# A change to a kernel

A Trainium2 kernel in raw Bass. Each change is traced through the code before it is run; then its result is given, and at the end why.

## The inputs

From the reference program:

~~~python
kernel_name = 'mk_gnn_preln_d4_gnn_r8_a6dd3f'
~~~

The reference program's inputs, by name, type and shape:

~~~text
x: float32 [6250, 64]
src: int32 [200000]
dst: int32 [200000]
edge_attr_16: float32 [200000, 16]
edge_attr_32: float32 [200000, 32]
L0_gnn_W_msg: float32 [2, 144, 128]
L0_gnn_b_msg: float32 [2, 128]
L0_gnn_W_ih: float32 [2, 192, 128]
L0_gnn_W_hh: float32 [2, 192, 64]
L0_gnn_b_ih: float32 [2, 192]
L0_gnn_b_hh: float32 [2, 192]
L1_gnn_W1: float32 [64, 128]
L1_gnn_b1: float32 [128]
L1_gnn_W2: float32 [128, 64]
L1_gnn_b2: float32 [64]
L2_gnn_W_l: float32 [64, 64]
L2_gnn_b_l: float32 [64]
L2_gnn_W_r: float32 [64, 64]
L2_gnn_W_e: float32 [16, 64]
L2_gnn_b_e: float32 [64]
L3_gnn_W1: float32 [64, 160]
L3_gnn_b1: float32 [64]
L3_gnn_W2: float32 [64, 64]
L3_gnn_b2: float32 [64]
L3_gnn_w_ih: float32 [192, 64]
L3_gnn_w_hh: float32 [192, 64]
L3_gnn_b_ih: float32 [192]
L3_gnn_b_hh: float32 [192]
~~~

## The kernel

This version passes the check below. Parts that the changes do not touch are left out, as marked.

~~~python
import concourse.bass as bass
from concourse import mybir
from contextlib import ExitStack
P = 128
N = 6250
E = 200000
H = 64
F16, F32 = 16, 32
NT = -(-N // P)
TB = 4
NB = -(-NT // TB)
NTP = NB * TB
CH = -(-E // P)
CHE = CH + 12
CHP = 13 * P
PAD_DST = 8191
GC = 6
TH = 3
GMAX = (CH + GC) * 171 >> 10
NG = -(-CH // GC)
# ... lines 21 to 23 left out
PAD_C = NG * GC
NV = NG - 1 + NT
VW = 316
SLOT = 64
VB = VW // 4 - 1
GL = NG + 3
FAR = 4096.0
SC = 6
# ... lines 32 to 38 left out
WT = P // DW
NW = NT * WT
# ... lines 41 to 45 left out
GF = 4
GS = GF + 2
NTQ = (NT + 3) // 4
CHB = CH + 5
DENSE = 4
ONES_F = 0x42600000
SHIFTED_F = 0x42000000
GWMAX = -(-(CH + GW) // GW)
# ... lines 54 to 61 stand in the diff
f8 = mybir.dt.float8e4
i32 = mybir.dt.int32
i16 = mybir.dt.int16
# ... lines 65 to 67 left out
AX = mybir.AxisListType.X
ds = bass.ds
def gnn(nc, D, out):
    with ExitStack() as ctx:
        def sb(name, shape, dt=f32):
            return ctx.enter_context(nc.sbuf_tensor(name, shape, dt))
        def ps(name, shape):
            return ctx.enter_context(nc.psum_tensor(name, shape, f32))
        def sem(name):
            return ctx.enter_context(nc.semaphore(name))
        arena = sb("arena", [P, CHE * E16W])
# ... lines 79 to 86 left out
        amat_w = [part(TC // 4) for _ in range(4)]
        amat = [a.bitcast(f8).rearrange("p (s d) -> p s d", d=P) for a in amat_w]
# ... lines 89 to 97 stand in the diff
        aux_s = part3(NTP, E16W)
# ... lines 99 to 114 stand in the diff
        keys = late[:, :].bitcast(f16).rearrange("p (c a) -> p c a", a=2)
        tile_tab = sb("tile_tab", [1, NT + 1, 8], i32)
        win_tab = x_flat[0:1, 0:2 * NW].bitcast(i32).rearrange("o (t q a w) -> o t q a w", q=1, a=2, w=WT)
        flag = sb("flag", [1, 4], i32)
# ... lines 119 to 125 left out
        ones_c = sb("ones_c", [P, 1])
        zrow_h = sb("zrow_h", [1, WC], bf16)
        W = {k: sb("sb_" + k, list(a.shape)) for k, a in D.items() if k[0] == "w"}
        scr = sb("scr", [P, 3 * CHP])
        hsp = [a.bitcast(bf16).rearrange("p (t f) -> p t f", f=3 * H) for a in (scr[:, 0:NT * 3 * H // 2], hsp_odd)]
# ... lines 131 to 135 left out
        lohi = sb("lohi", [P, 8])
        stat_w = sb("stat_w", [P, 2 * NW])
        VR = 4
        parts_end = VR * 3 * SC * E16W
        eparts_w = scr[:, 0:parts_end]
# ... lines 141 to 147 stand in the diff
        onehot_at = 2 * H
# ... lines 149 to 152 left out
        idx_st = stat_w[:, idx_at:idx_at + GC].bitcast(i32)
        ge_visit = stat_w[:, 0:VW // 2].bitcast(bf16)
# ... lines 155 to 161 stand in the diff
        rowi = scr[0:1, 6 * P:10 * P].bitcast(i32).rearrange("o (a p) -> o a p", p=P)
        cand = sb("cand", [P, TB, H])
        dif = sb("dif", [P, TB, H])
        cand_flat = cand[:, :, :].rearrange("p t f -> p (t f)")
# ... lines 166 to 183 left out
        oh_hi_i = [a.bitcast(i32).rearrange("p (j s k) -> p j s k", j=GW, k=2) for a in hi_words]
        oh_hi = [a.bitcast(f8).rearrange("p (j c) -> p j c", j=GW) for a in hi_words]
# ... lines 186 to 191 stand in the diff
        dsel = dst_word[:, :, 0].bitcast(i32)
        bound_words = [a[:, k * (NW // 2):(k + 1) * (NW // 2)] for a, n in ((scr, 8), (stat_w, 4), (late, 4)) for k in range(n)]
# ... lines 194 to 249 left out
        ps_flat = ps_all[:, :, :].rearrange("p b c -> p (b c)")
        ps_sums = ps_flat[:, 0:NT * SLOT].rearrange("p (t c) -> p t c", c=SLOT)[:, :, 0:3 * E16W]
# ... lines 252 to 254 left out
        ps_m = ps_back[:, 1, :]
        ps_acc = ps_back[:, 2, :]
        ps_z = [ps_zz[:, 0, :], ps_zz[:, 1, :]]
# ... lines 258 to 260 left out
        ps_pq = ps_acc[:, :].rearrange("p (n f) -> p n f", f=2 * H)
# ... lines 262 to 271 stand in the diff
        s_cum = sem("s_cum")
# ... lines 273 to 279 left out
        s_zero = sem("s_zero")
        s_bnd = sem("s_bnd")
        s_bndf = sem("s_bndf")
        s_tab = sem("s_tab")
        s_wsem = sem("s_wsem")
        s_keys = sem("s_keys")
        s_woh = [sem(f"s_woh{i}") for i in range(GS)]
        s_win = sem("s_win")
        s_winf = [sem(f"s_winf{i}") for i in range(GF)]
        s_at = [sem("s_at0"), sem("s_at1")]
        s_ast = [sem("s_ast0"), sem("s_ast1")]
        s_atf = [sem("s_atf0"), sem("s_atf1")]
        s_build = sem("s_build")
        s_al = [sem(f"s_al{j}") for j in range(4)]
        s_alf = [sem(f"s_alf{j}") for j in range(4)]
        s_or = sem("s_or")
        s_d = sem("s_d")
        s_df = sem("s_df")
        s_sp1 = sem("s_sp1")
        s_sp2 = sem("s_sp2")
        s_hsp = sem("s_hsp")
        s_flag1 = sem("s_flag1")
        s_flag = sem("s_flag")
        s_v = sem("s_v")
        s_pool = sem("s_pool")
        s_sq = sem("s_sq")
        s_sqd = sem("s_sqd")
        s_oh = sem("s_oh")
        s_ohT = sem("s_ohT")
        s_seg = [sem(f"s_seg{b}") for b in range(TH)]
# ... lines 310 to 316 left out
        s_hrdy = sem("s_hrdy")
        s_tw = sem("s_tw")
        s_twd = sem("s_twd")
        s_idx = sem("s_idx")
        s_g = [sem(f"s_g{j}") for j in range(GC)]
        s_gf = [sem(f"s_gf{b}") for b in range(TH)]
        s_acc = sem("s_acc")
        s_accf = sem("s_accf")
# ... lines 325 to 338 left out
        s_y = sem("s_y")
# ... lines 340 to 346 stand in the diff
        s_tp = sem("s_tp")
        s_stgf = sem("s_stgf")
        s_uT = sem("s_uT")
        s_hT = sem("s_hT")
# ... lines 351 to 353 left out
        s_gtf = sem("s_gtf")
        s_rz = sem("s_rz")
        s_rzf = sem("s_rzf")
# ... lines 357 to 360 left out
        s_qf = sem("s_qf")
# ... lines 362 to 367 left out
        def bc(ap2, n):
            return ap2.unsqueeze(2).broadcast_to([ap2.shape[0], ap2.shape[1], n])
        def first_chunk(eng, lo, g, size=GC, last=CH + GC - 1):
# ... lines 371 to 404 left out
        def load_range(eng, t, which=(0, 1)):
# ... lines 406 to 417 left out
        SPLIT = [(0, 13), (13, 26), (26, 39), (39, NT)]
# ... lines 419 to 422 left out
        def _(sp):
            sp.dma_start(dst_cm, D["dst_lin"].rearrange("(p k) -> p k", p=P)).then_inc(s_dst, 16)
            sp.dma_start(dst_i[:, :], D["dstT"]).then_inc(s_edge, 16)
            sp.dma_start(src_i[:, :], D["srcT"]).then_inc(s_edge, 16)
            sp.wait_ge(s_mm, 1)
            sp.sem_inc(s_mm, -1)
# ... lines 429 to 449 stand in the diff
                sp.wait_ge(s_alf[b], 1)
                sp.sem_inc(s_alf[b], -1)
                sp.dma_start(amat_w[b], a_dram[ds(t, 1), :, :].rearrange("o p c -> p (o c)")).then_inc(s_al[b], 16)
            def dense():
                with sp.Fori(0, NT // 4) as i:
# ... lines 455 to 473 stand in the diff
                    sp.sem_inc(s_hrdy, -1)
                    write_table(k)
                with sp.Else():
                    dense()
                    sp.wait_ge(s_hrdy, 1)
                    sp.sem_inc(s_hrdy, -1)
            rows = ptable.rearrange("(t p) f -> p t f", p=P)
            for t0, t1 in PT_SPLIT:
                sp.wait_ge(s_pt, 1)
                sp.sem_inc(s_pt, -1)
                sp.dma_start(rows[:, t0:t1, :], pair[:, t0:t1, H:]).then_inc(s_tw, 16)
# ... lines 485 to 490 stand in the diff
                else:
                    done = sp.value_load(group_tab[0:1, ds(g - AHEAD, 1)], min_val=1, max_val=NV)
# ... lines 493 to 509 left out
        def _(pool):
# ... lines 511 to 519 stand in the diff
            pool.affine_select(out=ident[:, :], in_=ident[:, :], compare_op=ALU.not_equal, fill=1.0,
# ... lines 521 to 532 left out
            pool.memset(zeros[:, :], 0.0)
# ... lines 534 to 540 stand in the diff
            for n in range(NV):
                pool.wait_ge(s_e2, n + 1)
                pool.tensor_tensor(eparts[:, n % VR, 2, :, :], eparts[:, n % VR, 1, :, :], eparts_h[:, n % VR, 1, :, :],
                                   ALU.subtract).then_inc(s_e3, 1)
# ... lines 545 to 551 left out
            def spread():
                pool.wait_ge(s_twd, 1)
                pool.sem_inc(s_twd, -1)
                with pool.Fori(0, NT) as t:
                    lo, ng = load_range(pool, t)
                    with pool.Fori(0, ng) as g:
                        c = first_chunk(pool, lo, g)
                        for b in range(TH):
                            pool.wait_ge(s_gf[b], 1)
                            pool.sem_inc(s_gf[b], -1)
                            pool.tensor_copy(idx_st[:, 2 * b:2 * b + 2], src_i[:, ds(c + 2 * b, 2)]).then_inc(s_idx, 1)
                            pool.wait_ge(s_idx, 1)
                            pool.sem_inc(s_idx, -1)
                            for j in (2 * b, 2 * b + 1):
                                pool.indirect_dma_start(
                                    gath[:, j, :], None, table,
                                    bass.IndirectOffsetOnAxis(ap=idx_st[:, j:j + 1], axis=0)).then_inc(s_g[j], 16)
# ... lines 569 to 586 left out
            def split_blocks(k):
# ... lines 588 to 590 left out
                t = (NB - 1) * TB
                split_block(to[:, t:NT, :], NT - t)
# ... lines 593 to 598 stand in the diff
                split_blocks(k)
            pool.wait_ge(s_twd, 1)
            pool.sem_inc(s_twd, -1)
            pool.sem_inc(s_free, RING)
            for g in range(NG):
                pool.wait_ge(s_free, 1)
                pool.sem_inc(s_free, -1)
                for j in range(GC):
                    pool.indirect_dma_start(
                        grow[:, g % RING, j, :], None, ptable,
                        bass.IndirectOffsetOnAxis(ap=src_i[:, g * GC + j:g * GC + j + 1], axis=0)).then_inc(s_row[g % RING], 16)
        @block.scalar
        def _(act):
# ... lines 612 to 618 stand in the diff
            def copy_uT(to=uT):
                act.wait_ge(s_tp, 1)
                act.sem_inc(s_tp, -1)
                act.sem_inc(s_stgf, 1)
                act.copy(to[:, :], ps_t[:, :]).then_inc(s_uT, 1)
            def copy_hT(to=hT):
                act.copy(to[:, :], ps_m[0:HX, :]).then_inc(s_hT, 1)
# ... lines 626 to 638 left out
            def gru():
                act.preload_act_table(ACT.Sigmoid)
                def turned(b):
                    copy_uT((uT, uT_odd)[b % 2])
                    copy_hT((hT, hT_odd)[b % 2])
                turned(0)
                turned(1)
                for b in range(NB):
                    sigmoid((ps_g, ps_g_odd)[b % 2])
                    if b + 2 < NB:
                        turned(b + 2)
                    tanh()
            def split(parts, rows, rest, scale=1.0):
                for i in range(len(SPLIT)):
                    t0, t1 = SPLIT[i]
                    if i == 0:
                        act.wait_ge(s_sp1, 1)
                        act.sem_inc(s_sp1, -1)
                    act.activation(parts[:, t0:t1, 0:H], rows[:, t0:t1, :], ACT.Copy, scale=scale).then_inc(s_sp2, 1)
                for p in (1, 2):
# ... lines 659 to 665 stand in the diff
            act.sem_inc(s_tab, -1)
# ... lines 667 to 677 left out
            for k in range(3):
                act.wait_ge(s_wc, 1)
                act.sem_inc(s_wc, -1)
                act.copy(W[f"w_i{k}"][:, :], bank_c[k][:, 256:256 + 3 * H])
                act.copy(W[f"w_h{k}"][:, :], bank_c[k][0:HX, 0:256]).then_inc(s_wcd, 1)
# ... lines 683 to 688 stand in the diff
                                      bias=neg_base[:, t:t + 1])
            def tile_keys(before, b):
                lo, n = load_range(act, before, (6, 7))
                with act.Fori(0, n) as g:
                    c = first_chunk(act, lo, g, RBG * 2 * SC, CH - 1)
                    act.activation(keys[:, ds(c + b * CHP, RBG * 2 * SC), :], bc(lokey[:, ds(c, RBG * 2 * SC)], 2),
                                   ACT.Identity, bias=neg_base[:, ds(before + 1, 1)])
                act.drain().then_inc(s_keys, 1)
# ... lines 697 to 702 stand in the diff
                    act.sem_inc(s_woh[w % GF], 1)
                    act.activation(amat[b][:, :, w * DW:(w + 1) * DW],
                                   bank_w[w % GF][:, 0:WC].rearrange("p (s d) -> p s d", d=DW), ACT.Copy,
                                   scale=1.0 / SCALE, saturate=False).then_inc(s_winf[w % GF], 1)
                act.drain().then_inc(s_at[b], 1)
# ... lines 708 to 712 left out
            with act.Fori(0, NT // 2) as i:
                tile_keys(i * 2, 1)
                build_tile(0)
# ... lines 716 to 732 stand in the diff
                op().then_inc(s_aT, 1)
            def root():
                act.preload_act_table(ACT.Sqrt)
                act.wait_ge(s_sq, 1)
                act.sem_inc(s_sq, -1)
                act.activation(rstd4[:, :], rstd4[:, :], ACT.Sqrt).then_inc(s_sqd, 1)
# ... lines 739 to 774 left out
            def visit(n, m, c):
                act.wait_ge(s_y, 1)
                act.sem_inc(s_y, -1)
# ... lines 778 to 783 stand in the diff
            gru()
        @block.tensor
        def _(pe):
            def zero_acc(stop):
                return pe.matmul(ps_acc[:, 0:3 * H], zrow_h[0:1, 0:P], zrow_h[0:1, 0:3 * H], start=not stop, stop=stop)
            def spread(k):
                total = pe.value_load(tile_tab[0:1, NT:NT + 1, 2], min_val=0, max_val=NT * GMAX)
                first = pe.snap(total * k * big)
                with pe.Fori(0, NT) as t:
                    (ng,) = load_range(pe, t, (1,))
                    before = pe.value_load(tile_tab[0:1, ds(t, 1), 2:3].rearrange("o w a -> o (w a)"), min_val=0, max_val=NT * GMAX)
                    pe.wait_ge(s_accf, 1)
                    pe.sem_inc(s_accf, -1)
                    zero_acc(False)
                    def add(g):
                        landed = pe.snap((first + before + g + 1) * 16)
                        for b in range(TH):
                            pe.wait_ge(s_oh, 1)
                            pe.sem_inc(s_oh, -1)
                            for j in (2 * b, 2 * b + 1):
                                pe.wait_ge(s_g[j], landed)
                                m = pe.matmul(ps_acc[:, 0:3 * H], onehot[:, j, :], gath[:, j, :], start=False, stop=False)
                            m.then_inc(s_seg[b], 1)
                            pe.drain().then_inc(s_gf[b], 1)
                    with pe.Fori(0, ng) as g:
                        add(g)
                    zero_acc(True).then_inc(s_acc, 1)
            def edge_net():
# ... lines 812 to 822 left out
                def seg(m):
                    pe.wait_ge(s_rl, 1)
                    pe.sem_inc(s_rl, -1)
                    for j in range(GC):
                        last = pe.matmul(ps_d[:, m % 2, 0:3 * H], masks[:, m, :, j], msg_h[:, m, j, :, :],
                                         start=j == 0, stop=j == GC - 1)
                    last.then_inc(s_sg, 1)
                def visit(n, m, t):
                    if n is None or n + 2 < NV:
# ... lines 832 to 837 stand in the diff
            def front(u, hh):
                pe.wait_ge(s_stg, 1)
                pe.sem_inc(s_stg, -1)
                if u:
                    for j in range(TB):
                        last = pe.transpose(ps_t[:, j * P:(j + 1) * P], stage[:, j, :], ident[:, :])
                if hh:
                    for j in range(TB):
                        last = pe.transpose(ps_m[0:HX, j * P:(j + 1) * P], hstage[:, j, :], ident[:, :])
# ... lines 847 to 859 left out
            def gru(k):
                front(True, True)
                turned()
                front(True, True)
                for b in range(NB):
                    if b == NB - 1:
                        pe.wait_ge(s_cdd, 1)
                        pe.sem_inc(s_cdd, -1)
                    gate_products(k, b % 2 == 1)
                    if b + 1 < NB:
                        turned()
                    if b + 2 < NB:
                        front(True, True)
            def tile(k, b):
                pe.wait_ge(s_al[b], 16)
                pe.sem_inc(s_al[b], -16)
                pe.wait_ge(s_df, 1)
                pe.sem_inc(s_df, -1)
                for i in range(NT):
                    last = pe.matmul(ps_z[b % 2][:, 0:3 * H], amat[b][:, i, :], hsp[k % 2][:, i, :],
                                     start=(i == 0), stop=(i == NT - 1))
                last.then_inc(s_d, 1)
            def dense(k):
                with pe.Fori(0, NT // 4):
                    for b in range(4):
                        tile(k, b)
                tile(k, 0)
# ... lines 887 to 900 left out
            def layer(k, first=None, second=None, hh=None, pq=False):
# ... lines 902 to 946 left out
                with pe.Else():
# ... lines 948 to 957 left out
                    block(NB - 1, pq)
# ... lines 959 to 967 stand in the diff
                        i, rest, more = k % GF, GF + k % 2, mores[k]
                        pe.wait_ge(s_winf[i], 1)
                        pe.sem_inc(s_winf[i], -1)
# ... lines 971 to 1040 left out
                          stop=True).then_inc(s_wc, 1)
            pe.wait_ge(s_wcd, 3)
# ... lines 1043 to 1054 stand in the diff
                    pe.sem_inc(s_hT, -1)
                for j in range(TB):
                    last = pe.transpose((ps_m, ps_acc)[b % 2][0:H, j * P:(j + 1) * P], aux[:, b * TB + j, :], ident[:, :])
# ... lines 1058 to 1076 stand in the diff
            pe.wait_ge(s_hsp, 1)
            pe.sem_inc(s_hsp, -1)
# ... lines 1079 to 1091 left out
        def _(v):
            def link(ins):
                ins.then_inc(s_v, 1)
                v.wait_ge(s_v, 1)
                v.sem_inc(s_v, -1)
# ... lines 1097 to 1118 stand in the diff
                link(v.tensor_scalar(mu4[:, :], mu4[:, :], 1.0 / H, None, ALU.mult))
# ... lines 1120 to 1123 left out
                v.reciprocal(rstd4[:, :], rstd4[:, :]).then_inc(s_sq, 1)
                v.wait_ge(s_sqd, 1)
# ... lines 1126 to 1139 left out
            def spread():
                with v.Fori(0, NT) as t:
                    lo, ng = load_range(v, t)
                    link(v.tensor_scalar(itile[:, :], iota_h[:, 0:P], tbase[:, ds(t, 1)], None, ALU.subtract))
                    with v.Fori(0, ng) as g:
                        c = first_chunk(v, lo, g)
                        for b in range(TH):
                            make_onehots(c, b)
                    tile_sum(t)
                link(v.tensor_scalar(pair[:, 0:NT, 0:H], pair[:, 0:NT, 0:H], 1.0 / SCALE, None, ALU.mult))
            def edge_net():
# ... lines 1151 to 1169 left out
                def visit(n, m, c2, before, t2, g1):
# ... lines 1171 to 1207 left out
                    v.tensor_tensor(msg[:, m, :, 2, :], msg[:, m, :, 1, :], msg_h[:, m, :, 1, :], ALU.subtract).then_inc(s_rl, 1)
# ... lines 1209 to 1214 stand in the diff
                mask(0, 0)
# ... lines 1216 to 1221 left out
                for k in (NV - 2, NV - 1):
                    before = visits(v, (k + 2) // 4, 1, 5)[(k + 2) % 4][1]
# ... lines 1224 to 1246 left out
            def gru(k):
                steps = [0]
                def rows(buf, b):
                    return buf[:, b * TB:(b + 1) * TB, :]
# ... lines 1251 to 1254 left out
                def stage_free():
# ... lines 1256 to 1262 stand in the diff
                    g = (ps_g, ps_g_odd)[b % 2]
# ... lines 1264 to 1368 left out
            def split(parts, rows, rest, scale=1.0):
                v.sem_inc(s_sp1, 1)
                for t0, t1 in SPLIT:
                    v.wait_ge(s_sp2, 1)
                    v.sem_inc(s_sp2, -1)
                    v.scalar_tensor_tensor(out=rest[:, t0:t1, :], in0=rows[:, t0:t1, :], scalar=scale,
                                           in1=parts[:, t0:t1, 0:H], op0=ALU.mult, op1=ALU.subtract).then_inc(s_sp1, 1)
# ... lines 1376 to 1382 stand in the diff
                    v.sem_inc(s_sp2, -1)
# ... lines 1384 to 1402 left out
            def low_rows():
                v.wait_ge(s_dl, 16)
                link(v.tensor_scalar(low_i, low_i, P - 1, None, ALU.bitwise_and))
# ... lines 1406 to 1428 stand in the diff
                for k in range(WT):
# ... lines 1430 to 1432 left out
                    i, rest, lo, more = k % GF, GF + k % 2, runs[k], runs[WT + k]
# ... lines 1434 to 1538 left out
            v.tensor_scalar(ge_visit, iota_h[:, 0:VW], vcol[:, 0:1], None, ALU.is_ge)
# ... lines 1540 to 1546 stand in the diff
                                itiles[:, :, :], ALU.is_equal).then_inc(s_mask, 1)
                rows = e16a[:, ds(c, SC), :]
                v.tensor_tensor(eparts[:, n % VR, 1, :, :], rows, upper(rows), ALU.subtract).then_inc(s_e2, 1)
            v.wait_ge(s_e16, 16)
            for n in range(NV):
                if n % 4 == 0:
# ... lines 1553 to 1560 stand in the diff
            link(v.tensor_scalar(rcnt[:, :], deg[:, :], 1.0, None, ALU.max))
# ... lines 1562 to 1580 left out
            v.tensor_scalar(srch, src_i[:, :], 9, None, ALU.logical_shift_right)
# ... lines 1582 to 1587 stand in the diff
                last = v.scalar_tensor_tensor(out=src_words[:, :, k], in0=srch[:, 0:CHB], scalar=float(k), in1=src_byte,
# ... lines 1589 to 1591 left out
            link(v.tensor_scalar(more_row, more_row, 14, None, ALU.arith_shift_right))
# ... lines 1593 to 1626 stand in the diff
                put_rows(b)
# ... lines 1628 to 1682 left out
    I = {k: np.asarray(a) for k, a in inputs.items()}
# ... lines 1684 to 1729 left out
    D = {k: nc.dram_tensor("in_" + k, a.shape, mybir.dt.from_np(a.dtype), kind="ExternalInput").ap()
         for k, a in A.items()}
# ... lines 1732 to 1736 left out
~~~

## The check

Each version is built for the chip and then run in the instruction-level simulator with its race detector on. The run must end, and the outputs must be finite and agree with the reference within bounds. A version can fail by a data race, a semaphore race, a deadlock, NaN or inf, wrong values, a read of memory that it has not written, or a refusal by the build. The simulator fills memory that was never written with NaN and refuses most reads of bytes that still belong to an earlier tile.

## Change 1, to the kernel above

~~~diff
--- before.py
+++ after.py
@@ -54,8 +54,8 @@
 TC = NT * P
 E16W = F16 + 1
 HX = H + 2 + E16W
-SCALE = 8.0
-BIG_BITS = 0x40404040
+SCALE = 1.0 / 16
+HW = H + 1
 f32 = mybir.dt.float32
 bf16 = mybir.dt.bfloat16
 f16 = mybir.dt.float16
@@ -89,9 +89,10 @@
         pair = part3(NTP, 2 * H)
         auxT_w = part(NTP * P)
         auxT = auxT_w[0:H, :]
+        aux = auxT_w[:, NTP * H:].rearrange("p (t f) -> p t f", f=H)
         hsp_odd = part(NT * 3 * H // 2)
-        split_rest = hsp_odd[:, 0:NTP * H].rearrange("p (t f) -> p t f", f=H)
-        ored = hsp_odd[:, 0:TC // 4].bitcast(i32)
+        first_sums = pair[:, :, :].rearrange("p t f -> p (t f)")[:, 0:NTP * HW].rearrange("p (t f) -> p t f", f=HW)
+        spare = hsp_odd[:, 0:NT * H].rearrange("p (t f) -> p t f", f=H)
         uT = part(TB * P)
         aT = part(TB * P)
         stage = part3(TB, 2 * H)
@@ -99,16 +100,22 @@
         x = sb("x", [P, NTP, H])
         x_flat = x[:, :, :].rearrange("p t f -> p (t f)")
         h = sb("h", [P, NTP, H])
-        aux = h
-        h_flat = h[:, :, :].rearrange("p t f -> p (t f)")
         deg = sb("deg", [P, NTP])
         mu = sb("mu", [P, NTP])
         rstd = sb("rstd", [P, NTP])
         dinv = sb("dinv", [P, NTP])
         rcnt = sb("rcnt", [P, NTP])
         has = sb("has", [P, NTP])
-        src_i = sb("src_i", [P, CHP], i32)
-        dst_s = sb("dst_s", [P, CHP], i16)
+        side = sb("side", [P, CHP + CHP // 2 + P * SC // 2 + VW * 6 + GL])
+        side_at = [0, CHP, CHP + CHP // 2, CHP + CHP // 2 + P * SC // 2, CHP + CHP // 2 + P * SC // 2 + VW * 6 + GL]
+        src_i = side[:, side_at[0]:side_at[1]].bitcast(i32)
+        dst_w = side[:, side_at[1]:side_at[2]]
+        dst_s = dst_w.bitcast(i16)
+        itiles_w = side[:, side_at[2]:side_at[3]]
+        itiles = itiles_w.bitcast(i16).rearrange("p (d j) -> p d j", j=SC)
+        vis_w = side[0:1, side_at[3]:side_at[4]]
+        VIS_USED = [(0, VB * 24), (VW * 6, VW * 6 + GL)]
+        hsp_first = side[:, 0:(NT * 3 * HW + 1) // 2].bitcast(bf16)[:, 0:NT * 3 * HW].rearrange("p (t f) -> p t f", f=3 * HW)
         late = sb("late", [P, 2 * CHP])
         lokey = x_flat[:, CHP:2 * CHP]
         dst_i = late[:, CHP:2 * CHP].bitcast(i32)
@@ -141,7 +148,6 @@
         eparts = eparts_w.rearrange("p (b k j f) -> p b k j f", b=VR, k=3, j=SC)
         eparts_h = eparts_w.bitcast(bf16).rearrange("p (b k j f w) -> p b k j f w", b=VR, k=3, j=SC, w=2)[:, :, :, :, :, 1]
         otile = scr[:, parts_end:parts_end + VR * P * SC // 2].bitcast(bf16).rearrange("p (b d j) -> p b d j", b=VR, j=SC)
-        vis_w = sb("vis_w", [1, VW * 6 + GL])
         visit_tab = vis_w[:, 0:VW * 6].bitcast(i32).rearrange("o (b a w) -> o b a w", a=6, w=4)
         group_tab = vis_w[:, VW * 6:VW * 6 + GL].bitcast(i32)
         red = stat_w[:, 0:2 * H].rearrange("p (b f) -> p b f", b=2)
@@ -155,7 +161,6 @@
         ge_here = stat_w[:, VW // 2:VW].bitcast(bf16)
         vcol = sb("vcol", [P, 4])
         vcol_h = sb("vcol_h", [P, 2], bf16)
-        itiles = sb("itiles", [P, P, SC], i16)
         rowp = scr[0:1, 0:2 * P].rearrange("o (p a) -> o p a", a=2)
         rowf = scr[0:1, 2 * P:6 * P].rearrange("o (a p) -> o a p", p=P)
         rowg = scr[0:1, 10 * P:14 * P + 8].rearrange("o (a p) -> o a p", p=P + 2)[:, :, 0:P + 1]
@@ -186,6 +191,10 @@
         more_row = scr[0:1, NT * F16:NT * F16 + NW].bitcast(i32)
         more_tab = more_row.rearrange("o (t q w) -> o t q w", q=1, w=WT)
         last_rows = scr[:, 0:NT * F16].rearrange("p (t f) -> p t f", f=F16)
+        sums16 = scr[:, NT * F16 + NW:NT * F16 + 2 * NW].rearrange("p (t f) -> p t f", f=F16)
+        out_at = [cand_flat[:, b * HW:(b + 1) * HW] for b in range(2)]
+        norm_x, norm_c, norm_sq, split_rest = [
+            arena[:, TC // 2 + k * NTP * H:TC // 2 + (k + 1) * NTP * H].rearrange("p (t f) -> p t f", f=H) for k in range(4)]
         srch = x_flat[:, 0:CHP].bitcast(i32)
         dsub = lokey.bitcast(i32)
         dsub_f = lokey
@@ -262,10 +271,16 @@
         edge_z = [z[:, :, 0:2 * 3 * H].rearrange("p b (c k f) -> p b c k f", c=2, k=3) for z in (ps_front, ps_back)]
         bank_w = [ps_z[0], ps_z[1], ps_t, ps_a]
         bank_c = [ps_t, ps_a, ps_m]
+        FIRST = 4 * 512
+        bank_d = [ps_flat[:, FIRST + b * 512:FIRST + b * 512 + 3 * HW] for b in range(2)]
         table = nc.dram_tensor("table", (NT * P, 3 * H), bf16).ap()
         ptable = nc.dram_tensor("ptable", (NT * P, H), f32).ap()
         a_dram = nc.dram_tensor("a_dram", (NT, P, TC // 4), f32).ap()
         low_dram = nc.dram_tensor("low_dram", (CHP * P,), bf16).ap()
+        dst_dram = nc.dram_tensor("dst_dram", (P, CHP // 2), f32).ap()
+        itiles_dram = nc.dram_tensor("itiles_dram", (P, P * SC // 2), f32).ap()
+        vis_dram = nc.dram_tensor("vis_dram", (1, VW * 6 + GL), f32).ap()
+        sums_dram = nc.dram_tensor("sums_dram", (P, NT * HW), f32).ap()
         s_x = sem("s_x")
         s_load = sem("s_load")
         s_cst = sem("s_cst")
@@ -340,7 +355,16 @@
         s_z = sem("s_z")
         s_r1 = sem("s_r1")
         s_rl = sem("s_rl")
-        s_auxT = sem("s_auxT")
+        s_aux = sem("s_aux")
+        s_park = sem("s_park")
+        s_side = sem("s_side")
+        s_xl = sem("s_xl")
+        s_dn = sem("s_dn")
+        s_red = sem("s_red")
+        s_dfr = sem("s_dfr")
+        s_so = sem("s_so")
+        s_sof = sem("s_sof")
+        s_sl = sem("s_sl")
         s_wc = sem("s_wc")
         s_wcd = sem("s_wcd")
         s_stg = sem("s_stg")
@@ -429,21 +453,48 @@
             sp.dma_start(arena[:, :], D["e16p"]).then_inc(s_e16, 16)
             for k in consts:
                 sp.dma_start(W[k][:, :], D[k]).then_inc(s_load, 16)
+            sp.wait_ge(s_tab, 1)
+            sp.sem_inc(s_tab, -1)
+            sp.dma_start(dst_dram, dst_w).then_inc(s_park, 16)
+            sp.dma_start(itiles_dram, itiles_w).then_inc(s_park, 16)
+            for lo, hi in VIS_USED:
+                sp.dma_start(vis_dram[:, lo:hi], vis_w[:, lo:hi]).then_inc(s_park, 16)
+            sp.wait_ge(s_xl, 1)
+            sp.sem_inc(s_xl, -1)
+            sp.dma_start(norm_x, D["x_nm"].rearrange("p (t f) -> p t f", f=H)).then_inc(s_x, 16)
             def store(t, b):
                 sp.wait_ge(s_at[b], 1)
                 sp.sem_inc(s_at[b], -1)
+                sp.sem_inc(s_dn, 1)
                 sp.dma_start(a_dram[ds(t, 1), :, :].rearrange("o p c -> p (o c)"), amat_w[b]).then_inc(s_ast[b], 16)
             def stored(b):
                 sp.wait_ge(s_ast[b], 16)
                 sp.sem_inc(s_ast[b], -16)
                 sp.sem_inc(s_atf[b], 1)
-            with sp.Fori(0, NT // 2) as i:
-                store(i * 2, 0)
-                store(i * 2 + 1, 1)
-                stored(0)
-                stored(1)
-            store(NT - 1, 0)
+            def sums_out(t, b):
+                sp.wait_ge(s_red, 1)
+                sp.sem_inc(s_red, -1)
+                sp.sem_inc(s_df, 1)
+                sp.sem_inc(s_dfr, 1)
+                sp.dma_start(sums_dram[:, ds(t * HW, HW)], out_at[b]).then_inc(s_so, 16)
+            def sums_stored():
+                sp.wait_ge(s_so, 16)
+                sp.sem_inc(s_so, -16)
+                sp.sem_inc(s_sof, 1)
+            def tile_out(t, b):
+                sums_out(t - 2, b)
+                store(t, b)
+                stored(1 - b)
+                sums_stored()
+            store(0, 0)
+            store(1, 1)
             stored(0)
+            with sp.Fori(1, NT // 2) as i:
+                tile_out(i * 2, 0)
+                tile_out(i * 2 + 1, 1)
+            tile_out(NT - 1, 0)
+            sp.dma_start(first_sums[:, 0:NT - 2, :], sums_dram[:, 0:(NT - 2) * HW].rearrange(
+                "p (t f) -> p t f", f=HW)).then_inc(s_sl, 16)
             sp.dma_start(low_i, D["dst_lin"].rearrange("(p k) -> p k", p=P)).then_inc(s_dl, 16)
             sp.dma_start(x[:, :, :], D["x_nm"].rearrange("p (t f) -> p t f", f=H)).then_inc(s_x, 16)
             def load_tile(t, b):
@@ -455,19 +506,28 @@
                     for b in range(4):
                         load_tile(i * 4 + b, b)
                 load_tile(NT - 1, 0)
+            def first_table():
+                for k in range(3):
+                    sp.dma_start(table.rearrange("(t p) f -> p t f", p=P)[:, :, k * H:(k + 1) * H],
+                                 hsp_first[:, :, k * HW:k * HW + H]).then_inc(s_tw, 16)
+                sp.wait_ge(s_tw, 48)
+                sp.sem_inc(s_tw, -48)
+                sp.sem_inc(s_twd, 1)
             def write_table(k):
                 sp.dma_start(table.rearrange("(t p) f -> p t f", p=P), hsp[k % 2][:, :, :]).then_inc(s_tw, 16)
                 sp.wait_ge(s_tw, 16)
                 sp.sem_inc(s_tw, -16)
                 sp.sem_inc(s_twd, 1)
-            dense()
-            sp.wait_ge(s_hrdy, 1)
-            sp.sem_inc(s_hrdy, -1)
             sp.wait_ge(s_flag, 1)
             sp.sem_inc(s_flag, -1)
             big = sp.value_load(flag[0:1, 0:1], min_val=0, max_val=1)
             with sp.If(big):
-                write_table(0)
+                first_table()
+            sp.dma_start(src_i, D["srcT"]).then_inc(s_side, 16)
+            sp.dma_start(dst_w, dst_dram).then_inc(s_side, 16)
+            sp.dma_start(itiles_w, itiles_dram).then_inc(s_side, 16)
+            for lo, hi in VIS_USED:
+                sp.dma_start(vis_w[:, lo:hi], vis_dram[:, lo:hi]).then_inc(s_side, 16)
             for k in range(1, 5):
                 with sp.If(big):
                     sp.wait_ge(s_hrdy, 1)
@@ -485,6 +545,7 @@
             sp.wait_ge(s_tw, 16 * len(PT_SPLIT))
             sp.sem_inc(s_tw, -16 * len(PT_SPLIT))
             sp.sem_inc(s_twd, 1)
+            sp.wait_ge(s_side, 80)
             def group(g, r, landed):
                 if isinstance(g, int) and not AHEAD <= g < NG - RING + AHEAD:
                     pass
@@ -511,9 +572,10 @@
             pool.memset(vcol_h[:, 0:1], 1.0)
             pool.iota(pcol_i[:, :], [[0, 1]], base=0, channel_multiplier=1)
             pool.iota(cidx_i, [[1, CHP]], base=1, channel_multiplier=0).then_inc(s_cst, 1)
-            for s in (s_gtf, s_rzf, s_accf, s_df, *s_gf, *s_seg, *s_woh, *s_winf, *s_atf, *s_alf, s_qf):
+            for s in (s_gtf, s_rzf, s_accf, s_df, s_dfr, s_sof, *s_gf, *s_seg, *s_woh, *s_winf, *s_atf, *s_alf, s_qf):
                 pool.sem_inc(s, 1)
-            pool.sem_inc(s_df, 1)
+            for s in (s_df, s_dfr, s_sof):
+                pool.sem_inc(s, 1)
             pool.memset(ident[:, :], 0.0).then_inc(s_pool, 1)
             pool.wait_ge(s_pool, 1)
             pool.sem_inc(s_pool, -1)
@@ -534,7 +596,7 @@
             pool.memset(zrow_h[:, :], 0.0)
             pool.memset(ones_c[:, :], 1.0).then_inc(s_ones, 1)
             pool.memset(flag[:, :], 0)
-            pool.memset(aux[:, :, :], 0.0).then_inc(s_zero, 1)
+            pool.memset(deg[:, :], 0.0).then_inc(s_zero, 1)
             pool.wait_ge(s_tab, 1)
             pool.sem_inc(s_tab, -1)
             pool.wait_ge(s_e16, 16)
@@ -593,6 +655,7 @@
                 pool.sem_inc(s_hsp, 1)
                 if k < 4:
                     pool.sem_inc(s_hrdy, 1)
+            pool.wait_ge(s_side, 80)
             for k in range(5):
                 with pool.If(big):
                     spread()
@@ -612,7 +675,7 @@
             def norm():
                 act.wait_ge(s_sq, 1)
                 act.sem_inc(s_sq, -1)
-                act.activation(pair[:, :, 0:H], pair[:, :, H:], ACT.Square).then_inc(s_sqd, 1)
+                act.activation(norm_sq, norm_c, ACT.Square).then_inc(s_sqd, 1)
                 act.wait_ge(s_sq, 1)
                 act.sem_inc(s_sq, -1)
                 act.activation(rstd[:, :], rstd[:, :], ACT.Sqrt).then_inc(s_sqd, 1)
@@ -659,7 +722,7 @@
                     for t0, t1 in SPLIT:
                         act.wait_ge(s_sp1, 1)
                         act.sem_inc(s_sp1, -1)
-                        act.activation(parts[:, t0:t1, p * H:(p + 1) * H], rest[:, t0:t1, :],
+                        act.activation(parts[:, t0:t1, p * HW:p * HW + H], rest[:, t0:t1, :],
                                        ACT.Copy).then_inc(s_sp2, 1)
             act.preload_act_table(ACT.Copy)
             act.wait_ge(s_tab, 1)
@@ -683,6 +746,8 @@
             act.wait_ge(s_sq, 1)
             act.sem_inc(s_sq, -1)
             act.activation(dinv[:, :], dinv[:, :], ACT.Sqrt).then_inc(s_sqd, 1)
+            norm()
+            split(hsp_first, h, split_rest, SCALE)
             act.preload_act_table(ACT.Copy)
             def all_keys(t, b):
                 return act.activation(keys[:, b * CHP:(b + 1) * CHP, :], bc(lokey, 2), ACT.Identity,
@@ -697,6 +762,8 @@
             def build_tile(b):
                 act.wait_ge(s_atf[b], 1)
                 act.sem_inc(s_atf[b], -1)
+                act.wait_ge(s_dfr, 1)
+                act.sem_inc(s_dfr, -1)
                 for w in range(WT):
                     act.wait_ge(s_win, 1)
                     act.sem_inc(s_win, -1)
@@ -716,17 +783,15 @@
                 tile_keys(i * 2 + 1, 0)
                 build_tile(1)
             build_tile(0)
-            for b in range(NB):
-                act.wait_ge(s_tp, 1)
-                act.sem_inc(s_tp, -1)
-                act.copy(auxT[:, b * TB * P:(b + 1) * TB * P], (ps_m, ps_acc)[b % 2][0:H, :]).then_inc(s_hT, 1)
-            norm()
-            split(hsp[0], h, split_rest, SCALE)
             act.wait_ge(s_low, 1)
             act.sem_inc(s_low, -1)
             act.dma_start(low_dram.rearrange("(p k) -> p k", p=P), low_b).then_inc(s_lowd, 16)
             act.wait_ge(s_lowd, 16)
             gru()
+            for b in range(NB):
+                act.wait_ge(s_tp, 1)
+                act.sem_inc(s_tp, -1)
+                act.copy(auxT[:, b * TB * P:(b + 1) * TB * P], (ps_m, ps_acc)[b % 2][0:H, :]).then_inc(s_hT, 1)
             def product(op):
                 act.wait_ge(s_a, 1)
                 act.sem_inc(s_a, -1)
@@ -778,6 +843,7 @@
                 act.activation(msg[:, m, :, 0, :], msg[:, m, :, 2, :], ACT.Relu).then_inc(s_r1, 1)
                 if n is None or n + DEEP < NV:
                     edge_rows(c, m)
+            act.wait_ge(s_side, 80)
             for m, (c,) in enumerate(visits(act, 0, 0, 1)):
                 edge_rows(c, m)
             all_visits(act, 5, 6, visit)
@@ -832,6 +898,7 @@
                         new(t, (m + 2) % DEEP)
                     seg(m)
                 new(0, 0)
+                pe.wait_ge(s_side, 80)
                 t1 = pe.value_load(visit_tab[0:1, 0:1, 2, 3:4].rearrange("o b w -> o (b w)"), min_val=0, max_val=NT - 1)
                 new(t1, 1)
                 all_visits(pe, 3, 4, visit)
@@ -959,9 +1026,19 @@
                 if pq:
                     late_rows()
                     late_products()
-            def build_tile(t, dense=False):
+            def first_dense(b):
+                pe.wait_ge(s_dn, 1)
+                pe.sem_inc(s_dn, -1)
+                pe.wait_ge(s_df, 1)
+                pe.sem_inc(s_df, -1)
+                for i in range(NT):
+                    last = pe.matmul(bank_d[b], amat[b][:, i, :], hsp_first[:, i, :], start=i == 0, stop=i == NT - 1)
+                last.then_inc(s_d, 1)
+            def build_tile(t, before, dense=False):
                 if True:
                     for k in range(WT):
+                        if k == 1 and before is not None:
+                            first_dense(before)
                         if k == 0:
                             mores = load_runs(pe, more_tab[0:1, ds(t, 1), 0, :].rearrange("o t w -> o (t w)"),
                                               (GWMAX - 1,))
@@ -1043,12 +1120,27 @@
             pe.sem_inc(s_wcd, -3)
             pe.wait_ge(s_build, 1)
             pe.sem_inc(s_build, -1)
-            with pe.Fori(0, DENSE) as t:
-                build_tile(t, True)
-            with pe.Fori(DENSE, NT) as t:
-                build_tile(t)
-            pe.wait_ge(s_stg, 1)
-            pe.sem_inc(s_stg, -1)
+            build_tile(0, None, True)
+            build_tile(1, 0, True)
+            with pe.Fori(1, DENSE // 2) as i:
+                build_tile(i * 2, 1, True)
+                build_tile(i * 2 + 1, 0, True)
+            with pe.Fori(DENSE // 2, NT // 2) as i:
+                build_tile(i * 2, 1)
+                build_tile(i * 2 + 1, 0)
+            build_tile(NT - 1, 1)
+            first_dense(0)
+            pe.wait_ge(s_or, 1)
+            pe.sem_inc(s_or, -1)
+            pe.matmul(ps_m[0:1, 0:1], ones_c[:, :], lohi[:, 7:8], start=True, stop=True).then_inc(s_flag1, 1)
+            pe.wait_ge(s_flag, 1)
+            pe.sem_inc(s_flag, -1)
+            big = pe.value_load(flag[0:1, 0:1], min_val=0, max_val=1)
+            with pe.If(big):
+                spread(0)
+            gru(0)
+            pe.wait_ge(s_aux, 1)
+            pe.sem_inc(s_aux, -1)
             for b in range(NB):
                 if b >= 2:
                     pe.wait_ge(s_hT, 1)
@@ -1058,19 +1150,6 @@
                 last.then_inc(s_tp, 1)
             pe.wait_ge(s_hT, 2)
             pe.sem_inc(s_hT, -2)
-            pe.sem_inc(s_auxT, 1)
-            pe.wait_ge(s_hsp, 1)
-            pe.sem_inc(s_hsp, -1)
-            dense(0)
-            pe.wait_ge(s_or, 1)
-            pe.sem_inc(s_or, -1)
-            pe.matmul(ps_m[0:1, 0:1], ones_c[:, :], lohi[:, 7:8], start=True, stop=True).then_inc(s_flag1, 1)
-            pe.wait_ge(s_flag, 1)
-            pe.sem_inc(s_flag, -1)
-            big = pe.value_load(flag[0:1, 0:1], min_val=0, max_val=1)
-            with pe.If(big):
-                spread(0)
-            gru(0)
             layer(1, hh=1)
             layer(2, lambda b: pe.matmul(ps_a[:, :], W["w_c1"][:, :], uT[:, :], start=True, stop=True),
                   lambda j, col: pe.matmul(ps_g[:, j, 0:H], aT[:, col], W["w_c2"][:, :], start=True, stop=True))
@@ -1097,22 +1176,18 @@
             def block_of(buf, b):
                 return buf[:, ds(b * TB, TB), :]
             def norm():
-                link(v.reduce_sum(mu[:, :], x[:, :, :], AX))
+                link(v.reduce_sum(mu[:, :], norm_x, AX))
                 link(v.tensor_scalar(mu[:, :], mu[:, :], 1.0 / H, None, ALU.mult))
-                v.tensor_tensor(pair[:, :, H:], x[:, :, :], bc(mu[:, :], H), ALU.subtract).then_inc(s_sq, 1)
+                v.tensor_tensor(norm_c, norm_x, bc(mu[:, :], H), ALU.subtract).then_inc(s_sq, 1)
                 v.wait_ge(s_sqd, 1)
                 v.sem_inc(s_sqd, -1)
-                link(v.reduce_sum(rstd[:, :], pair[:, :, 0:H], AX))
+                link(v.reduce_sum(rstd[:, :], norm_sq, AX))
                 link(v.tensor_scalar(rstd[:, :], rstd[:, :], 1.0 / H, EPS, ALU.mult, ALU.add))
                 v.reciprocal(rstd[:, :], rstd[:, :]).then_inc(s_sq, 1)
                 v.wait_ge(s_sqd, 1)
                 v.sem_inc(s_sqd, -1)
-                v.wait_ge(s_auxT, 1)
-                v.sem_inc(s_auxT, -1)
-                link(v.tensor_copy(aux_s, aux[:, :, 0:E16W]))
-                link(v.scalar_tensor_tensor(out=h[:, :, :], in0=pair[:, :, H:], scalar=0.0,
+                link(v.scalar_tensor_tensor(out=h[:, :, :], in0=norm_c, scalar=0.0,
                                             in1=bc(rstd[:, :], H), op0=ALU.max, op1=ALU.mult))
-                link(v.memset(pair[:, NT:, 0:H], 0.0))
             def norm_block(b):
                 xb = block_of(x, b)
                 link(v.reduce_sum(mu4[:, :], xb, AX))
@@ -1209,6 +1284,7 @@
                     if has(-2):
                         total(before, m).then_inc(s_v, 1)
                 v.memset(pair[:, :, 0:H], 0.0)
+                v.wait_ge(s_side, 80)
                 t1 = v.value_load(visit_tab[0:1, 0:1, 2, 3:4].rearrange("o b w -> o (b w)"), min_val=0, max_val=NT - 1)
                 c1 = v.value_load(visit_tab[0:1, 0:1, 2, 0:1].rearrange("o b w -> o (b w)"), min_val=0, max_val=PAD_C)
                 link(v.tensor_copy(drel[:, 0, :], dst_s[:, 0:GC]))
@@ -1256,7 +1332,11 @@
                     v.wait_ge(s_stgf, 1)
                     v.sem_inc(s_stgf, -1)
                 def put(b):
-                    v.tensor_copy(stage[:, :, :], rows(pair, b))
+                    if k == 0:
+                        v.tensor_copy(stage[:, :, 0:H], rows(first_sums, b)[:, :, 0:H])
+                        v.tensor_tensor(stage[:, :, H:], rows(h, b), bc(deg[:, b * TB:(b + 1) * TB], H), ALU.mult)
+                    else:
+                        v.tensor_copy(stage[:, :, :], rows(pair, b))
                     v.tensor_copy(hstage[:, :, 0:H], rows(h, b))
                     v.tensor_copy(hstage[:, :, H + 2:HX], rows(aux_s, b)).then_inc(s_stg, 1)
                 def block(b):
@@ -1376,7 +1456,7 @@
                 for t0, t1 in SPLIT:
                     v.wait_ge(s_sp2, 1)
                     v.sem_inc(s_sp2, -1)
-                    v.tensor_tensor(rest[:, t0:t1, :], rest[:, t0:t1, :], parts[:, t0:t1, H:2 * H],
+                    v.tensor_tensor(rest[:, t0:t1, :], rest[:, t0:t1, :], parts[:, t0:t1, HW:HW + H],
                                     ALU.subtract).then_inc(s_sp1, 1)
                 for _ in SPLIT:
                     v.wait_ge(s_sp2, 1)
@@ -1406,23 +1486,24 @@
                 link(v.tensor_copy(low_b, low_i))
                 v.sem_inc(s_low, 1)
                 link(v.memset(hstage[:, :, H:H + 2], 1.0))
-            def first_sums():
-                v.sem_inc(s_hsp, 1)
-                low_rows()
-                def tile(t, b):
+            def sums_of(out, bank):
+                return v.tensor_reduce(out, bank.rearrange("p (k f) -> p f k", k=3), AX, ALU.add)
+            def last_sums(t):
+                v.wait_ge(s_d, 1)
+                v.sem_inc(s_d, -1)
+                link(sums_of(first_sums[:, t, :], bank_d[t % 2]))
+                v.sem_inc(s_df, 1)
+            def build_tile(t, sums, dense=False):
+                if sums:
+                    b = v.snap(t & 1)
+                    v.wait_ge(s_sof, 1)
+                    v.sem_inc(s_sof, -1)
                     v.wait_ge(s_d, 1)
                     v.sem_inc(s_d, -1)
-                    link(v.tensor_tensor(ored, ored, amat[b].rearrange("p s d -> p (s d)").bitcast(i32),
-                                         ALU.bitwise_or))
-                    v.sem_inc(s_alf[b], 1)
-                    link(v.tensor_reduce(pair[:, ds(t, 1), 0:H],
-                                         ps_z[b % 2][:, 0:3 * H].rearrange("p (k f) -> p f k", k=3), AX, ALU.add))
-                    v.sem_inc(s_df, 1)
-                with v.Fori(0, NT // 4) as i:
-                    for b in range(4):
-                        tile(i * 4 + b, b)
-                tile(NT - 1, 0)
-            def build_tile(t, dense=False):
+                    slot = nc.s_assert_within(v.snap(b * HW), 0, HW, skip_runtime_bounds_check_because="one of two slots")
+                    bank = nc.s_assert_within(v.snap(b * 512 + FIRST), FIRST, FIRST + 512,
+                                              skip_runtime_bounds_check_because="one of two banks")
+                    sums_of(cand_flat[:, ds(slot, HW)], ps_flat[:, ds(bank, 3 * HW)]).then_inc(s_red, 1)
                 v.wait_ge(s_keys, 1)
                 v.sem_inc(s_keys, -1)
                 at = nc.s_assert_within(v.snap((t & 1) * CHP), 0, CHP, skip_runtime_bounds_check_because="one of two buffers")
@@ -1540,7 +1621,7 @@
             v.tensor_scalar(ge_here, iota_h[:, 0:VW], vcol[:, 1:2], None, ALU.is_ge).then_inc(s_ge, 1)
             visit_table()
             v.wait_ge(s_zero, 1)
-            v.sem_inc(s_tab, 3)
+            v.sem_inc(s_tab, 4)
             def features(n, c):
                 v.wait_ge(s_rel, n + 1)
                 v.tensor_tensor(otile[:, n % VR, :, :], drel[:, n % VR, :].unsqueeze(1).broadcast_to([P, P, GC]),
@@ -1553,8 +1634,10 @@
                     chunks = visit_chunks(v, n // 4)
                 features(n, chunks[n % 4])
             v.wait_ge(s_st, NV + 1)
-            link(v.tensor_reduce(aux[:, 0:NT, 0:E16W], ps_sums.rearrange("p t (k f) -> p t f k", k=3), AX, ALU.add))
-            link(v.tensor_copy(deg[:, :], aux[:, :, F16]))
+            by_part = ps_sums.rearrange("p t (k f) -> p t f k", k=3)
+            v.tensor_reduce(deg[:, 0:NT], by_part[:, :, F16, :], AX, ALU.add)
+            link(v.tensor_reduce(sums16, by_part[:, :, 0:F16, :], AX, ALU.add))
+            v.sem_inc(s_xl, 1)
             v.tensor_tensor_scan(rstd[:, :], deg[:, :], zeros[:, :], 0.0, ALU.add, ALU.add).then_inc(s_cum, 1)
             link(v.tensor_scalar(dinv[:, :], deg[:, :], 1.0, None, ALU.add))
             v.reciprocal(dinv[:, :], dinv[:, :]).then_inc(s_sq, 1)
@@ -1582,6 +1665,14 @@
             link(v.tensor_scalar(src_byte.bitcast(i32), src_byte.bitcast(i32), 26, None, ALU.logical_shift_left))
             link(v.tensor_scalar(src_byte.bitcast(i32), src_byte.bitcast(i32), SHIFTED_F, None, ALU.bitwise_or))
             link(v.tensor_scalar(src_byte, src_byte, 1.0 / 32, None, ALU.mult))
+            v.wait_ge(s_park, 64)
+            for k in range(3):
+                v.memset(hsp_first[:, :, k * HW + H:(k + 1) * HW], SCALE if k == 0 else 0.0)
+            v.wait_ge(s_sqd, 1)
+            v.sem_inc(s_sqd, -1)
+            v.wait_ge(s_x, 16)
+            norm()
+            split(hsp_first, h, split_rest, SCALE)
             for w in range(WT):
                 v.tensor_scalar(iota_w[:, w, :, :].rearrange("p s a -> p (s a)"), iota_h[:, 0:P], float(w * P), None, ALU.add)
             for k in range(NTQ):
@@ -1593,34 +1684,43 @@
             v.tensor_copy(win_tab[:, :, :, 0, :], first_row.rearrange("o (t q w) -> o t q w", q=1, w=WT))
             link(v.tensor_copy(win_tab[:, :, :, 1, :], more_row.rearrange("o (t q w) -> o t q w", q=1, w=WT)))
             v.sem_inc(s_build, 2)
-            with v.Fori(0, DENSE) as t:
+            with v.Fori(0, 2) as t:
+                build_tile(t, False, True)
+            with v.Fori(2, DENSE) as t:
+                build_tile(t, True, True)
+            with v.Fori(DENSE, NT) as t:
                 build_tile(t, True)
-            with v.Fori(DENSE, NT) as t:
-                build_tile(t)
-            v.wait_ge(s_sqd, 1)
-            v.sem_inc(s_sqd, -1)
+            link(v.memset(lohi[:, 0:1], 0.0))
+            v.memset(first_sums[:, NT:, :], 0.0)
+            link(v.memset(aux_s, 0.0))
+            v.tensor_copy(aux_s[:, 0:NT, 0:F16], sums16)
+            link(v.tensor_copy(aux_s[:, :, F16:], deg[:, :].unsqueeze(2)))
+            link(v.memset(aux, 0.0))
+            v.tensor_copy(aux[:, :, 0:E16W], aux_s)
+            last_sums(NT - 2)
             v.wait_ge(s_lgd, 1)
             v.sem_inc(s_lgd, -1)
-            link(v.tensor_tensor(aux[:, 0:NT, 32:32 + F16], last_rows, bc(has[:, 0:NT], F16), ALU.mult))
-            link(v.tensor_copy(aux[:, :, 48:49], has[:, :].unsqueeze(2)))
-            v.memset(aux[:, :, 49:50], 1.0).then_inc(s_stg, 1)
-            v.wait_ge(s_x, 16)
-            norm()
-            split(hsp[0], h, split_rest, SCALE)
-            v.sem_inc(s_hrdy, 1)
-            link(v.memset(ored, 0))
-            first_sums()
-            link(v.tensor_scalar(ored, ored, BIG_BITS, None, ALU.bitwise_and))
-            link(v.reduce_max(lohi[:, 6:7], ored, AX))
-            v.tensor_scalar(lohi[:, 7:8], lohi[:, 6:7], 1.0, None, ALU.min).then_inc(s_or, 1)
+            v.tensor_tensor(aux[:, 0:NT, 32:32 + F16], last_rows, bc(has[:, 0:NT], F16), ALU.mult)
+            v.tensor_copy(aux[:, :, 48:49], has[:, :].unsqueeze(2))
+            v.memset(aux[:, :, 49:50], 1.0).then_inc(s_aux, 1)
+            low_rows()
+            last_sums(NT - 1)
+            v.wait_ge(s_sl, 16)
+            link(v.tensor_tensor(mu[:, 0:NT], first_sums[:, 0:NT, H], deg[:, 0:NT], ALU.is_equal))
+            link(v.tensor_reduce(lohi[:, 6:7], mu[:, 0:NT], AX, ALU.min))
+            v.tensor_scalar(lohi[:, 7:8], lohi[:, 6:7], -1.0, 1.0, ALU.mult, ALU.add).then_inc(s_or, 1)
             v.wait_ge(s_flag1, 1)
             v.sem_inc(s_flag1, -1)
             link(v.tensor_scalar(flag[0:1, 0:1], ps_m[0:1, 0:1], 1.0, None, ALU.min))
             v.sem_inc(s_flag, 4)
             big = v.value_load(flag[0:1, 0:1], min_val=0, max_val=1)
             with v.If(big):
+                v.wait_ge(s_side, 80)
                 spread()
-            link(v.tensor_tensor(pair[:, :, H:], h[:, :, :], bc(deg[:, :], H), ALU.mult))
+                link(v.tensor_copy(spare, pair[:, 0:NT, 0:H]))
+                link(v.tensor_copy(first_sums[:, 0:NT, 0:H], spare))
+                link(v.memset(first_sums[:, NT:, :], 0.0))
+            v.wait_ge(s_x, 32)
             gru(0)
             def gru_staged(b):
                 link(v.tensor_tensor(stage[:, :, H:], block_of(h, b), bc(deg[:, ds(b * TB, TB)], H), ALU.mult))
~~~

### Trace

1. The hunks, in order.
- Constants: `SCALE` becomes 1/16 and `HW` = 65.
- Layout: `aux` moves into `auxT_w`, `first_sums` into `pair`. `side` holds `src_i`, `dst_w`, `itiles_w`, `vis_w`, overlaid by `hsp_first`. `norm_x`, `norm_c`, `norm_sq` and `split_rest` lie in `arena`; `out_at` in `cand_flat`.
- PSUM and DRAM: `bank_d` at banks 4 and 5; four new DRAM buffers.
- Semaphores: `s_park`, `s_side`, `s_xl`, `s_dn`, `s_red`, `s_dfr`, `s_so`, `s_sof`, `s_sl`, `s_aux`.
- SP: parking, an early `norm_x` load, a new store loop, reload of `side`.
- Pool: initial counts, `deg` memset, a side wait.
- Scalar: early norm and split, an `s_dfr` wait per tile, later auxT copies.
- Tensor: `first_dense` interleaved with the build, transposes after `gru(0)`.
- Vector: per-tile sums, new flag test, new `k == 0` branch in `put(b)`.

2. Does the parking count match? SP sends `dst_dram`, `itiles_dram` and two `VIS_USED` pieces: 4 × 16 = 64, which is `v.wait_ge(s_park, 64)`. The reload sends src, dst, itiles and two pieces: 5 × 16 = 80, matching every `s_side` wait. `v.sem_inc(s_tab, 4)` adds one token for the new SP consumer.

3. Does `hsp_first` fit in `side`? It needs (49·3·65 + 1)//2 = 4778 words. `side` has 1664 + 832 + 384 + 1896 + 52 = 4828, so it fits. Vector and Scalar fill it after `s_park` and after Vector's own `srch` and `src_byte` reads. SP reloads over it after `s_flag`, which follows `s_or`, which follows the last dense product's sum. In the big branch `first_table()` waits 48 on `s_tw` first.

4. Does the build loop deadlock? NT = 49.
- `s_dfr` starts at 2 and gains 47 from `sums_out` (t−2 = 0..46), total 49; Scalar takes one per tile, 49.
- `s_df` starts at 2, gains 47, and the 49 `first_dense` calls take 49; two `last_sums` leave 2 for later layers.
- `s_dn` gets 49 and loses 49.
- Vector sums 0..46 take 47 `s_sof` from 2 + 47.
First trips: tensor `build_tile(1, 0)` does dense 0 at k = 1, after SP `store(0, 0)`. Vector tile 2 waits `s_d`, sums bank 4 to slot 0 and raises `s_red`. SP `tile_out(2, 0)` then raises `s_dfr`, letting Scalar build tile 2. No cycle appears.

5. Do banks and slots agree? Tensor `build_tile(i*2, 1)` multiplies tile 2i−1 into bank 5; Vector at odd t sums tile t−2 from bank 5. Tile 48 goes to bank 4 and `last_sums(48)` reads `bank_d[0]`. The exact owners of banks 4 and 5 among `ps_front` and `ps_back` are in lines left out. The products are spaced by `s_df`, and the flag product into `ps_m` follows `s_or`, after both last sums.

6. Is the sum slot reused safely? `sums_stored()` runs once per `tile_out`, with one DMA in flight on `s_so`. Slot 0, written for tile 0, is rewritten at t = 4 only after an `s_sof` given by `tile_out(2, 0)`. The load into `first_sums[:, 0:47]` follows all 47 stores; Vector writes columns 47, 48 and the tail, which are disjoint, and waits 16 on `s_sl` before reading.

7. Are the a_dram stores all waited on? Stores with b = 0 are tiles 0, 2, ..., 48: 25. The passing code had `store(NT - 1, 0)` then `stored(0)`. Now `stored(0)` runs once before the loop and once in each `tile_out(i*2 + 1, 1)` for i = 1..23: 24 in all. The last call, `tile_out(NT - 1, 0)`, does `stored(1 - b)`, that is `stored(1)`. For b = 1 there are 24 stores and 23 + 1 = 24 waits. So the store of tile 48 leaves 16 in `s_ast[0]`, with no wait in the printed code.

8. Does something else order that store? It reads `amat_w[0]` and writes `a_dram[48]`. Nothing printed between that call and the first `load_tile` waits on `s_ast[0]`. SP next waits `s_flag`. That chain comes from tensor reads, sums, `s_so` and `s_sl`, none of which completes on this store; `s_sl` is another DMA's completion. Then in `sp.Else()` for k = 1, `dense()` calls `load_tile(0, 0)`. `s_alf[0]` is still at its initial 1, since the old first dense pass is gone. The load writes `amat_w[0]`, which the unfinished store may still read. Later `load_tile(NT - 1, 0)` reads `a_dram[48]`, which the store writes.

9. Could the shared SP queue order them? The Trainium skill's DMA page says two DMAs through the same engine or queue are not ordered: a later one can read bytes an earlier one has not landed, and the completion semaphore is the ordering available. Later DMAs' semaphores say nothing firm about this store. In practice the store would finish long before, so the values would be right, but the ordering is missing.

10. Are the moved x and aux reads ordered? `norm` waits `s_x` 16, raised only by the `norm_x` load, since the full x load is issued after the whole build; before `gru(0)` the wait is 32. `norm_x` is loaded after `s_xl`, behind `s_st` = NV + 1 and Vector's last e16 reads. `aux` is zeroed and filled before `s_aux`, which tensor takes before the transposes. These close.

11. Does the flag test make sense? The extra column of `hsp_first` is `SCALE` = 1/16 in part 0 and zero in the others. Each row sum is compared with `deg`, assuming adjacency counts carry the inverse factor. The factors on the operand side are partly in lines left out, so nothing failing follows here.

12. Forecast: the counts of the new pipeline balance except `s_ast[0]`, short one wait. On the dense path the tile 48 store is unordered with the reload of `amat_w[0]` and with the read of `a_dram[48]`. A data race report is the likeliest first failure. The remaining doubt is whether the detector takes the shared queue as an order.

Verdict before the run: it fails with a data race (chance of passing: 35 in 100).

### Result

The version passed the check. It also gave the right result on a Trainium2 chip.

## Why change 1 passed

A near version failed with a data race:

~~~text
RaceCondition: Single-core race (core 0)
WRITE(arena) without proper synchronization with prior op READ(arena) which is DVE instruction #2893, but this WRITE is only synchronized with DVE instructions through #2891.
Prior Instruction I-38866 : DVE TensorTensor out=[dt.int32@stat_w_set:[[1568, 128], [1, 294]]] in=[dt.uint8@arena_set:R[DVE_tmp_38869][[107100, 128], [52, 3], [1, 49], [0, 2]], dt.float32@arena_set:R[DVE_tmp_38877][[26775, 128], [2, 3], [0, 49], [1, 2]]] op=AluOpType.mult  update:S[s_wsem]++1
Current Instruction I-39118 : DVE Memset out=[dt.float32@arena_set+25824:[[26775, 128], [1, 884]]] mode=Const constant=0  update:S[s_v]++1
~~~

From that version to this one:

~~~diff
--- before.py
+++ after.py
@@ -1691,4 +1691,5 @@
             with v.Fori(DENSE, NT) as t:
                 build_tile(t, True)
+            link(v.memset(lohi[:, 0:1], 0.0))
             v.memset(first_sums[:, NT:, :], 0.0)
             link(v.memset(aux_s, 0.0))
~~~

The easiest place to break is the clearing after the build loops. `link(v.memset(aux_s, 0.0))` writes 52 × 17 = 884 words per partition, matching the message's Memset of 884 at arena+25824. Its wait comes only after that write, and the `first_sums` memset before it has no wait.

In the near version, the prior instruction is a DVE TensorTensor that reads `arena` at register-held places, writes `stat_w` and raises `s_wsem`. It likely belongs to the last `build_tile`, whose body is partly left out. It is #2893, while Vector had waited only through #2891.

The added `link(v.memset(lohi[:, 0:1], 0.0))` increments `s_v` and waits for it. Vector is strict FIFO by the Trainium skill, so this later completion covers #2893. The rule, in line with the message, is that the checker wants a wait or an explicit drain even between two DVE instructions, where one writes bytes that the other touches. Whether the chip would suffer without it is not run.

The unwaited store of tile 48 is closed elsewhere. The `first_sums` load follows it on SP, and both span 128 partitions, hence 16 engines each. The skill's DMA page says each increment lands after every earlier write of its engine. `v.wait_ge(s_sl, 16)` therefore covers the store, before `s_or`, `s_flag1`, `s_flag` and the reload.

The trace in hindsight. The forecast was wrong. Step 7 counted correctly: 25 stores against 24 waits on `s_ast[0]`. Step 8 then erred with "none of which completes on this store". `s_sl` belongs to a load issued after the store, and its full 16 comes from all 16 engines.

Step 9 applied the rule about dependent DMAs without a wait, but here SP waits on `s_flag`, which descends from `v.wait_ge(s_sl, 16)`. It overlooked the strongly ordered increment. The page's warning that a later DMA's semaphore says nothing about an earlier DMA concerns a later DMA on fewer engines; both shapes here lead with 128 partitions. The printed code and the page showed this before the run.

Step 3 took `GL` as 52. With `NG` = 261, `GL = NG + 3` is 264, so `side` has 5040 words and not 4828; `hsp_first` with 4778 fits either way.

No step visited `link(v.memset(lohi[:, 0:1], 0.0))`. Step 10 closed `aux` by its consumers, without asking what ordered the new `aux_s` write after the build's reads of `arena`.

To carry over. When a DMA loses its own wait, check whether a later DMA on the same queue, covering the same engines, is waited to its full count before the bytes are reused. When a memset of reused arena bytes follows a loop, look for a completion wait between the loop's last read and the memset, even on one engine.
